# GNN kernel: an on-chip sortedness test of the edge list, a conditional reordering path across SP, DVE and Pool, and seven last-edge tables instead of four

A Trainium2 kernel in raw Bass, reviewed for correctness before it was run.

## The reference

~~~python
import numpy as np
import jax
import jax.numpy as jnp
def _softmax(x, axis=-1):
    return jax.nn.softmax(x, axis=axis)
def _gelu(x):
    return jax.nn.gelu(x, approximate=True)
def _silu(x):
    return jax.nn.silu(x)
def _sigmoid(x):
    return jax.nn.sigmoid(x)
def _layernorm(x, axis=-1, eps=1e-05):
    m = jnp.mean(x, axis=axis, keepdims=True)
    v = jnp.var(x, axis=axis, keepdims=True)
    return (x - m) / jnp.sqrt(v + eps)
def _scatter_add(tgt, idx, src, axis=0):
    return tgt.at[idx].add(src)
def _segment_sum(src, seg, n):
    return jax.ops.segment_sum(src, seg, n)
kernel_name = 'mk_gnn_resnorm_d2_gnn_r64_e41d4e'
def setup_inputs(seed: int=0):
    np.random.seed(seed)
    _w = jnp.asarray
    def _rec_inputs():
        import jax
        import jax.numpy as jnp
        _gk = jax.random.key(seed)
        x = -0.0005121 + 1.001 * jax.random.normal(jax.random.fold_in(_gk, 1), (100000, 32), jnp.float32)
        src = jax.random.randint(jax.random.fold_in(_gk, 2), (50000,), 0, 100000, jnp.int32)
        dst = jnp.minimum((100000 * jax.random.uniform(jax.random.fold_in(_gk, 3), (50000,)) ** 2.0).astype(jnp.int32), 99999)
        _o = jnp.argsort(dst, stable=True)
        src = src[_o]
        dst = dst[_o]
        edge_attr_32 = jax.random.uniform(jax.random.fold_in(_gk, 12), (50000, 32), jnp.float32, 0.0, 1)
        edge_weight = jax.random.uniform(jax.random.fold_in(_gk, 14), (50000,), jnp.float32, 0.0, 0.999999)
        node_vec = jax.random.uniform(jax.random.fold_in(_gk, 15), (100000,), jnp.float32, 0.0, 1)
        node_vec_n2 = jax.random.uniform(jax.random.fold_in(_gk, 16), (100000,), jnp.float32, 0.0, 1)
        node_vec_n3 = jax.random.uniform(jax.random.fold_in(_gk, 17), (100000,), jnp.float32, 0.0, 1)
        return (x, src, dst, edge_attr_32, edge_weight, node_vec, node_vec_n2, node_vec_n3)
    x, src, dst, edge_attr_32, edge_weight, node_vec, node_vec_n2, node_vec_n3 = _rec_inputs()
    def _L0_gnn_setup():
        import jax, jax.numpy as jnp
        import numpy as np
        N = 100000
        E = 25000
        DIMS = [32, 32, 32]
        K = 3
        NEG_SLOPE = 0.01
        EPS = 1e-05
        def _gcn_norm(src, dst, w, n):
            deg = jax.ops.segment_sum(w, dst, num_segments=n)
            dinv = jnp.where(deg > 0, jax.lax.rsqrt(deg), 0.0)
            return dinv[src] * w * dinv[dst]
        def _tagconv(x, src, dst, norm, W, b, n):
            out = x @ W[0]
            h = x
            for k in range(1, W.shape[0]):
                h = jax.ops.segment_sum(norm[:, None] * h[src], dst, num_segments=n)
                out = out + h @ W[k]
            return out + b
        def _batchnorm_nodes(x, gamma, beta):
            mu = jnp.mean(x, axis=1, keepdims=True)
            var = jnp.mean((x - mu) ** 2, axis=1, keepdims=True)
            return (x - mu) * jax.lax.rsqrt(var + EPS) * gamma[:, None] + beta[:, None]
        key = jax.random.key(seed)
        ks = jax.random.split(key, 8)
        x = jax.random.normal(ks[0], (N, DIMS[0]), jnp.float32)
        edge_index = jax.random.randint(ks[1], (2, E), 0, N, jnp.int64)
        edge_weights = jax.random.uniform(ks[2], (E,), jnp.float32)
        feature_mask = jax.random.uniform(ks[3], (N,), jnp.float32)
        W0 = jax.random.normal(ks[4], (K + 1, DIMS[0], DIMS[1]), jnp.float32) / np.float32(np.sqrt(DIMS[0]))
        b0 = jnp.zeros((DIMS[1],), jnp.float32)
        W1 = jax.random.normal(ks[5], (K + 1, DIMS[1], DIMS[2]), jnp.float32) / np.float32(np.sqrt(DIMS[1]))
        b1 = jnp.zeros((DIMS[2],), jnp.float32)
        gamma0 = jnp.ones((N,), jnp.float32)
        beta0 = jnp.zeros((N,), jnp.float32)
        return dict(x=x, edge_index=edge_index, edge_weights=edge_weights, feature_mask=feature_mask, W0=W0, b0=b0, W1=W1, b1=b1, gamma0=gamma0, beta0=beta0)
    _L0_gnn_all = _L0_gnn_setup()
    _L0_gnn_in = {k: v for k, v in _L0_gnn_all.items() if k in ('W0', 'b0', 'W1', 'b1')}
    del _L0_gnn_all
    def _L1_gnn_setup():
        import jax, jax.numpy as jnp
        import numpy as np
        N_NODES = 100000
        N_EDGES = 25000
        D_FEAT = 32
        key = jax.random.key(seed)
        k1, k2, k3, k4 = jax.random.split(key, 4)
        rel = jax.random.normal(k1, (N_NODES, D_FEAT), dtype=jnp.float32)
        pattern = jax.random.uniform(k2, (N_EDGES, D_FEAT), dtype=jnp.float32)
        src = jax.random.randint(k3, (N_EDGES,), 0, N_NODES, dtype=jnp.int64)
        dst = jax.random.randint(k4, (N_EDGES,), 0, N_NODES, dtype=jnp.int64)
        return {'rel': rel, 'pattern': pattern, 'src': src, 'dst': dst}
    _L1_gnn_all = _L1_gnn_setup()
    _L1_gnn_in = {k: v for k, v in _L1_gnn_all.items() if k in ()}
    del _L1_gnn_all
    return {'x': x, 'src': src, 'dst': dst, 'edge_attr_32': edge_attr_32, 'edge_weight': edge_weight, 'node_vec': node_vec, 'node_vec_n2': node_vec_n2, 'node_vec_n3': node_vec_n3, 'L0_gnn_W0': _L0_gnn_in['W0'], 'L0_gnn_b0': _L0_gnn_in['b0'], 'L0_gnn_W1': _L0_gnn_in['W1'], 'L0_gnn_b1': _L0_gnn_in['b1']}
def reference(x, src, dst, edge_attr_32, edge_weight, node_vec, node_vec_n2, node_vec_n3, L0_gnn_W0, L0_gnn_b0, L0_gnn_W1, L0_gnn_b1):
    import jax
    import jax.numpy as jnp
    def _L0_gnn_ref(x, edge_index, edge_weights, feature_mask, W0, b0, W1, b1, gamma0, beta0):
        import jax, jax.numpy as jnp
        import numpy as np
        N = 100000
        E = 25000
        DIMS = [32, 32, 32]
        K = 3
        NEG_SLOPE = 0.01
        EPS = 1e-05
        def _gcn_norm(src, dst, w, n):
            deg = jax.ops.segment_sum(w, dst, num_segments=n)
            dinv = jnp.where(deg > 0, jax.lax.rsqrt(deg), 0.0)
            return dinv[src] * w * dinv[dst]
        def _tagconv(x, src, dst, norm, W, b, n):
            out = x @ W[0]
            h = x
            for k in range(1, W.shape[0]):
                h = jax.ops.segment_sum(norm[:, None] * h[src], dst, num_segments=n)
                out = out + h @ W[k]
            return out + b
        def _batchnorm_nodes(x, gamma, beta):
            mu = jnp.mean(x, axis=1, keepdims=True)
            var = jnp.mean((x - mu) ** 2, axis=1, keepdims=True)
            return (x - mu) * jax.lax.rsqrt(var + EPS) * gamma[:, None] + beta[:, None]
        src, dst = (edge_index[0], edge_index[1])
        norm = _gcn_norm(src, dst, edge_weights, N)
        out = _tagconv(x, src, dst, norm, W0, b0, N)
        out = _batchnorm_nodes(out, gamma0, beta0)
        out = jnp.where(out > 0, out, NEG_SLOPE * out)
        out = _tagconv(out, src, dst, norm, W1, b1, N)
        return out * feature_mask[:, None]
    def _L1_gnn_ref(rel, pattern, src, dst):
        import jax, jax.numpy as jnp
        import numpy as np
        N_NODES = 100000
        N_EDGES = 25000
        D_FEAT = 32
        msg = rel[src] * pattern
        sums = jax.ops.segment_sum(msg, dst, num_segments=N_NODES)
        deg = jax.ops.segment_sum(jnp.ones((msg.shape[0],), msg.dtype), dst, num_segments=N_NODES)
        h_N = sums / jnp.maximum(deg, 1.0)[:, None]
        return h_N + rel
    edge_index = jnp.stack([src, dst])
    x = _layernorm(x + _L0_gnn_ref(x, edge_index, edge_weight, node_vec, L0_gnn_W0, L0_gnn_b0, L0_gnn_W1, L0_gnn_b1, node_vec_n2, node_vec_n3), axis=-1)
    x = _layernorm(x + _L1_gnn_ref(x, edge_attr_32, src, dst), axis=-1)
    return x
_drawn_inputs = setup_inputs
def setup_inputs(seed=0):
    import zlib
    import numpy as np
    out = dict(_drawn_inputs(seed))
    spreads = {'L0_gnn_b0': (0.0, 0.29), 'L0_gnn_b1': (0.0, 0.1)}
    factors = {}
    for name, (base, spread) in spreads.items():
        noise = np.random.default_rng([zlib.crc32(name.encode()), seed]).standard_normal(out[name].shape)
        drawn = base * np.exp(spread * noise) if base else spread * noise
        out[name] = jnp.asarray(drawn.astype(out[name].dtype))
    for name, factor in factors.items():
        out[name] = (out[name] * factor).astype(out[name].dtype)
    return out
~~~

## The kernel before

This version passed the check below.

Parts that the change does not touch are left out, as marked.

~~~python
import concourse.bass as bass
from concourse import mybir
from contextlib import ExitStack
F32 = mybir.dt.float32
I32 = mybir.dt.int32
ALU = mybir.AluOpType
ACT = mybir.ActivationFunctionType
AX = mybir.AxisListType
P = 128
N = 100000
E = 50000
D = 32
HOPS = 3
EPS = 1e-5
SLOPE = 0.01
J = 392
EP = P * J
EB = 28
JC = 400
CB = 8
CN = JC // (2 * CB)
JX = JC + 2 * CB
NB = 56
NBLK = 14
NP = P * NB * NBLK
LASTP, LASTC = (N - (NBLK - 1) * P * NB) // NB, (N - (NBLK - 1) * P * NB) % NB
ITS = 7
PADV = 200000.0
TROWS = P * JC
LT = 4
ST = 2
PER = 16 * CB // ST
LEAD = 6
HT = 20
GC = 4
def gnn_program(nc, x, src, dst, attr, weight, nv, gamma, beta, W0, b0, W1, b1, out):
    ctx = ExitStack()
    with ctx:
        def sb(name, shape, dt=F32):
            return ctx.enter_context(nc.sbuf_tensor(name, shape, dt))
        def sem(name):
            return ctx.enter_context(nc.semaphore(name))
        def sems(name):
            return [sem(f"{name}{s}") for s in range(2)]
        def dram(name, shape, dt=F32):
            return nc.dram_tensor(name, shape, dt, kind="Internal").ap()
        e_src = dram("e_src", (EP,), I32)
        e_dst = dram("e_dst", (EP,), I32)
        e_w = dram("e_w", (EP,))
        e_attr = dram("e_attr", (EP, D))
        node_lasts = [dram(f"node_lasts{k}", (NP + P, 1)) for k in range(LT)]
        node_last = dram("node_last", (NP + P, 1))
        edge_info = dram("edge_info", (1 + EP, 2))
        node_sum = [dram(f"node_sum{k}", (NP + P, D)) for k in range(ST)]
        agg_sum = [dram(f"agg_sum{k}", (NP + P, D)) for k in range(ST)]
        x_cent = dram("x_cent", (NP, D))
        node_tab = dram("node_tab", (NP, D))
        hop_tab = [dram(f"hop_tab{k}", (1 + TROWS + P, D)) for k in range(HOPS - 1)]
        ident = sb("ident", [P, P])
        cmat = sb("cmat", [P, P])
        before = sb("before", [P, P])
        after = sb("after", [P, P])
        ones = sb("ones", [P, J])
        zeros = sb("zeros", [P, (NP + P) // P])
        col_i = sb("col_i", [P, JC])
        part_c = sb("part_c", [P, 4])
        padi = sb("padi", [1, P * J - E], I32)
        bd = sb("bd", [P, 2 * (HOPS + 1) * P])
        brow = sb("brow", [1, 2 * 512])
        e_i = sb("e_i", [P, 2, J], I32)
        same = sb("same", [P, J])
        rcnt = sb("rcnt", [P, J])
        sidx = sb("sidx", [P, J], I32)
        mat = sb("mat", [P, P])
        sm = sb("sm", [P, 48])
        ci32 = sb("ci32", [P, 4], I32)
        w1 = sb("w1", [P, JX])
        w2 = sb("w2", [P, JX])
        gidx = sb("gidx", [P, JX], I32)
        srcc = sb("srcc", [P, JX], I32)
        ridx = sb("ridx", [P, JX], I32)
        uidx = sb("uidx", [P, JX], I32)
# ... lines 83 to 96 left out
        W = NB * D
# ... lines 98 to 112 left out
        at = [0, 4 * W]
        def early(s, *shape, dt=F32):
            n = 1
            for d in shape:
# ... lines 117 to 129 left out
        t_f = early(0, JC)
        lb = early(0, 4 * P)
        live = early(0, JC)
        d_e = early(1, J)
        w_e = early(1, J)
        edge_no = early(1, J)
        last = early(1, J)
        head = early(1, J)
        deg = early(1, J)
        cnt = early(1, J)
        ddst = early(1, J)
        rv = early(1, J)
        eg = early(1, JX, 2)
        ei = early(1, J, 2)
        mat2 = early(1, P)
        lasts = [work[:, t * (NP + P) // P:(t + 1) * (NP + P) // P] for t in range(LT)]
        xt = [sb(f"xt{i}", [P, 4 * P]) for i in range(2)]
        gb = [sb(f"gb{s}", [P, 2 * NB]) for s in range(2)]
        st = [sb(f"st{s}", [P, 2 * NB]) for s in range(2)]
        ps_t = [ctx.enter_context(nc.psum_tensor(f"ps_t{i}", [P, 512], F32)) for i in range(2)]
        ps_o = [ctx.enter_context(nc.psum_tensor(f"ps_o{i}", [P, 512], F32)) for i in range(2)]
        ps_x = [ctx.enter_context(nc.psum_tensor(f"ps_x{i}", [P, 512], F32)) for i in range(2)]
        ps_b = ctx.enter_context(nc.psum_tensor("ps_b", [P, 512], F32))
        ps_c = ctx.enter_context(nc.psum_tensor("ps_c", [P, 512], F32))
        def b_split(t, r):
            return t.rearrange("(a b) -> a b", a=r)
        def ev(t):
            return t.rearrange("(p j) -> p j", p=P)
        attr_v = e_attr.rearrange("(p j) f -> p (j f)", p=P)
        def hop_rows(k):
            return hop_tab[k][1:1 + TROWS, :].rearrange("(p j) f -> p (j f)", p=P)
# ... lines 161 to 172 left out
        def zero_block(eng, t, it, s):
            h = W // 4
            eng.dma_start(node_rows(t, it * 2 + s).rearrange("p (a b) -> p a b", a=4),
                          zeros[:, 0:h].unsqueeze(1).to_broadcast([P, 4, h])).then_inc(big0, 16)
        phase_done = sem("phase_done")
        phase_no = {}
        def phase_end(eng, name):
            phase_no[name] = phase_no.get(name, 0) + 1
            eng.drain().then_inc(phase_done, 1)
            eng.wait_ge(phase_done, 5 * phase_no[name])
        def so_far(round, turns, it, per, more, extra=0):
            at = it * per + more + round * extra
            return at if round == 0 else turns * (round * per) + at
        class Chain:
# ... lines 187 to 195 left out
            def end(self):
                self.per = self.n
        def rolled(eng, count, body, upto=None, last_apart=0):
            body(0)
            with eng.Fori(1, count - last_apart) as it:
                if upto is None:
                    body(it)
                else:
                    with eng.If(it < upto):
                        body(it)
            for it in range(count - last_apart, count):
                body(it)
        def first(it):
            return isinstance(it, int) and it == 0
        copied = sem("copied")
        zeroed = sem("zeroed")
        tabs0 = sem("tabs0")
        big0 = sem("big0")
        consts = sem("consts")
        loaded = sem("loaded")
        cols_ready = sem("cols_ready")
        spread = sem("spread")
        info_out = sem("info_out")
        wts = sem("wts")
        wts_done = sem("wts_done")
        consts_ready = sem("consts_ready")
        bd0 = sem("bd0")
        act_own = sem("act_own")
        root_in = sem("root_in")
        root_out = sem("root_out")
        lasts_in = sem("lasts_in")
# ... lines 227 to 238 left out
        fold_chain = []
        rs = dict(staged=sems("rstg"), scattered=[sem(f"rsct{t}") for t in range(LT)])
        rg = dict(staged=sems("gstg"), gathered=sems("ggat"))
        eg_s = dict(staged=sems("estg"), gathered=sems("egat"))
        a0 = dict(xl=sems("a0x"), xst=sems("a0s"), tr=sem("a0t"), cp=sem("a0c"), mm=sem("a0m"), ev=sem("a0e"))
        dense = [dict(ul=sems(f"dul{i}_"), cen=sem(f"dce{i}"), sq=sem(f"dsq{i}"), var=sem(f"dva{i}"),
                      both=sem(f"dbo{i}"), root=sem(f"dro{i}"), done=sem(f"ddn{i}"), stored=sems(f"dst{i}_"),
                      chain=f"dch{i}") for i in range(3)]
        dense[0].update(scaled=sem("dsc0"), shifted=sem("dsh0"))
        bs = dict(tr=sem("btr"), cp=sem("bcp"), mm=sem("bmm"), ev=sem("bev"))
        xc_in = sems("xc_in")
        centred = sem("centred")
        ls = dict(attr=sems("lat"), gathered=sems("lga"), staged=sems("lst"), masked=sems("lmk"), scanned=sem("lsc"),
                  ready=sems("lrd"), scattered=sems("lsx"), carried=sem("lca"))
        block = ctx.enter_context(nc.Block())
        def hop_sp(sp, h, n):
            q, k = hs, h % (HOPS - 1)
            def body(it):
                for s in range(2):
                    sp.wait_ge(q["rowed"], so_far(h, n, it, 2, s + 1))
                    sp.dma_start(hop_rows(k)[:, bass.ds(it * (2 * CB * D) + s * CB * D, CB * D)],
                                 r_[s][:, 0:CB * D]).then_inc(q["written"][s], 16)
            rolled(sp, CN, body, n)
        def hop_act(act, h, n):
            q, k = hs, h % (HOPS - 1)
            idx = srcc if k == 0 else ridx
            def stage(it, s):
                col = it * (2 * CB) + s * CB
                nc.scalar.copy(istage[s][:, 0:CB], idx[:, bass.ds(col, CB)]).then_inc(q["staged"][s], 1)
                nc.scalar.copy(fj(m_[s], CB + 1),
                               over_f(maskc[:, bass.ds(it * (2 * (CB + 1)) + s * (CB + 1), CB + 1)])
# ... lines 270 to 280 left out
        def hop_dve(dve, h, n):
            q, k = hs, h % (HOPS - 1)
            wt = w1 if k == 0 else w2
            ch = hop_chain[0]
            nc.vector.memset(s_[1][:, 0:D * (CB + 1)], 0.0).then_inc(q["carried"], 1)
            dve.wait_ge(q["carried"], 2 * h + 1)
            def body(it):
# ... lines 288 to 301 left out
            dve.wait_ge(spread, spread_no[f"h{h}"])
            nc.vector.tensor_copy(carry[:, :], ps_c[:, 0:D]).then_inc(q["carried"], 1)
        def hop_pe(pe, h, n):
            q = hs
            pe.wait_ge(q["scanned"], n * (2 * (h + 1)))
            nc.tensor.matmul(ps_c[:, 0:D], matc[:, :], fj(s_[1], CB + 1)[:, :, CB], start=True, stop=True
                             ).then_inc(spread, 1)
        def scatter(pool, tabs, idx, data, done, it, s, j, per, round=0, turns=0):
            k = len(tabs)
            before_it = (s * per + j) // k
# ... lines 312 to 314 left out
            pool.indirect_dma_start(out=tabs[j % k], out_offset=bass.IndirectOffsetOnAxis(ap=idx, axis=0),
                                    in_=data, in_offset=None).then_inc(done[j % k], 16)
        def hop_pool(pool, h, n):
            q, k = hs, h % (HOPS - 1)
# ... lines 319 to 333 left out
            pool.indirect_dma_start(out=hop_tab[k], out_offset=bass.IndirectOffsetOnAxis(ap=ci32[:, 1:2], axis=0),
                                    in_=carry[:, :], in_offset=None, compute_op=ALU.add).then_inc(fixed, 16)
            nfix[0] += 1
            pool.wait_ge(fixed, 16 * nfix[0])
# ... lines 338 to 347 left out
        def fold_sp(sp, c, n):
            q = fs
            def body(it):
                for s in range(2):
                    if not first(it):
                        sp.wait_ge(q["transposed"], so_far(c, n, it, 4, s * 2 - 2))
                    for k in range(HOPS - 1):
                        sp.dma_start(tl_[s][:, k * CB * D:(k + 1) * CB * D],
                                     hop_rows(k)[:, bass.ds(it * (2 * CB * D) + s * CB * D, CB * D)]
                                     ).then_inc(q["loaded"][s], 16)
            rolled(sp, CN, body, n)
        def fold_act(act, c, n):
# ... lines 360 to 366 left out
            def body(it):
                for s in range(2):
# ... lines 369 to 377 left out
                    for g in range(2):
                        act.wait_ge(q["transposed"], so_far(c, n, it, 4, s * 2 + g + 1))
                        if not (first(it) and s == 0):
                            act.wait_ge(q["mult"], so_far(c, n, it, 4, s * 2 + g - 1))
                        nc.scalar.copy(tt_[g][:, :], ps_t[g][:, 0:HOPS * P]).then_inc(q["copied"], 1)
            for s in range(2):
                stage(0, s)
            rolled(act, CN, body, n)
        def fold_pe(pe, c, n):
            q = fs
            def body(it):
                for s in range(2):
                    pe.wait_ge(q["loaded"][s], so_far(c, n, it, 16 * (HOPS - 1), 16 * (HOPS - 1)))
                    pe.wait_ge(q["rowed"], so_far(c, n, it, 2, s + 1))
                    for g in range(2):
                        if not (first(it) and s == 0):
                            pe.wait_ge(q["copied"], so_far(c, n, it, 4, s * 2 + g - 1))
                        for k in range(HOPS):
                            of = hb_[s][:, g * P:(g + 1) * P] if k == HOPS - 1 else \
# ... lines 397 to 401 left out
                    for g in range(2):
                        pe.wait_ge(q["copied"], so_far(c, n, it, 4, s * 2 + g + 1))
                        for k in range(HOPS):
                            ins = nc.tensor.matmul(ps_o[s][:, g * P:(g + 1) * P], tt_[g][:, k * P:(k + 1) * P],
# ... lines 406 to 416 left out
        def fold_dve(dve, c, n):
            q = fs
            ch = fold_chain[0]
            nc.vector.memset(s_[1][:, 0:D * (CB + 1)], 0.0).then_inc(q["carried"], 1)
            dve.wait_ge(q["carried"], 3 * c + 1)
            def body(it):
# ... lines 423 to 445 left out
            dve.wait_ge(spread, spread_no[f"f{c}"])
            nc.vector.tensor_copy(tt_[0][0:D, 0:P], ps_c[0:D, 0:P]).then_inc(q["carried"], 1)
            dve.wait_ge(spread, spread_no[f"f{c}"] + 1)
            nc.vector.tensor_scalar(carry[:, :], ps_b[:, 0:D], sdh[:, 0:1], None, ALU.mult).then_inc(q["carried"], 1)
# ... lines 450 to 482 left out
        PARTS = [4, 4, 4, 2]
        def prod_pe(pe, q, have, c, last_apart=0, centre=False):
            def body(it):
                for s in range(2):
                    rows_in = have(it, s)
                    at = 0
                    for i, m in enumerate(PARTS):
# ... lines 490 to 498 left out
                        if not (first(it) and s == 0 and i < 2):
                            pe.wait_ge(q["ev"], no - 1)
                        for g in range(m):
                            to = ps_o[i % 2][:, g * P:(g + 1) * P]
# ... lines 503 to 514 left out
        def prod_act(act, q, it, s):
            for i, m in enumerate(PARTS):
# ... lines 517 to 520 left out
                nc.scalar.copy(xt[i % 2][:, 0:m * P], ps_t[i % 2][:, 0:m * P]).then_inc(q["cp"], 1)
        def x_load(eng, it, s, to, done):
            if isinstance(it, int) and it == ITS - 1 and s == 1:
                b = NBLK - 1
# ... lines 525 to 529 left out
            else:
                eng.dma_start(to, node_rows(x, it * 2 + s)).then_inc(done, 16)
        def final(it, s):
            return isinstance(it, int) and it == ITS - 1 and s == 1
        def dense_sp(sp, i):
# ... lines 535 to 558 left out
            def store(it, s):
# ... lines 560 to 563 left out
                elif i == 1:
                    sp.dma_start(node_rows(node_tab, b), nd[:, bass.ds(b * W, W)]).then_inc(q["stored"][s], 16)
                elif final(it, s):
                    n0 = b * P * NB
# ... lines 568 to 584 left out
        def dense_act(act, i):
            q = dense[i]
            def body(it):
# ... lines 588 to 590 left out
                for s in range(2):
                    act.wait_ge(q["var"], it * 2 + s + 1)
                    nc.scalar.activation(st[s][:, NB:2 * NB], st[s][:, NB:2 * NB], ACT.Sqrt).then_inc(q["root"], 1)
                if i == 0:
                    for s in range(2):
# ... lines 596 to 615 left out
        def dense_dve(dve, i):
            q = dense[i]
            ch = Chain(dve, q["chain"])
            def body(it):
                ch.begin(it)
                for s in range(2):
# ... lines 622 to 625 left out
                    if not first(it) and i == 0:
                        dve.wait_ge(bs["tr"], (it * 2 + s - 1) * 4)
                    dve.wait_ge(q["both"], it * 4 + 2 * s + 2 if i == 1 else b + 1)
                    if i == 2:
                        nc.vector.scalar_tensor_tensor(cb[s], blk, 2.0, ub[s], ALU.mult, ALU.add
                                                       ).then_inc(q["cen"], 1)
                    elif i == 0:
                        nc.vector.tensor_tensor(cb[s], blk, ub[s], ALU.add).then_inc(q["cen"], 1)
                    else:
                        ch.link(nc.vector.tensor_tensor(cb[s], blk, ub[s], ALU.add))
                        dve.wait_ge(xc_in[s], it * 16 + 16)
                        nc.vector.tensor_tensor(cb[s], cb[s], sq[s], ALU.add).then_inc(q["cen"], 1)
                for s in range(2):
                    b = it * 2 + s
# ... lines 640 to 643 left out
                for s in range(2):
# ... lines 645 to 647 left out
                    if i == 0:
                        dve.wait_ge(gb_in[s], it * 32 + 32 + (32 if final(it, s) else 0))
                        ch.link(nc.vector.tensor_tensor(st[s][:, NB:2 * NB], st[s][:, NB:2 * NB], gb[s][:, 0:NB],
                                                        ALU.mult))
                    to = nd[:, bass.ds(b * W, W)] if i == 1 else cb[s]
                    nc.vector.tensor_tensor(rows(to), rows(cb[s]), over_row(st[s][:, NB:2 * NB]), ALU.mult
                                            ).then_inc(q["scaled"] if i == 0 else q["done"], 1)
                if i == 0:
                    for s in range(2):
# ... lines 657 to 659 left out
                    for s in range(2):
                        o = 0
                        for p, m in enumerate(PARTS):
                            dve.wait_ge(bs["mm"], it * 8 + s * 4 + p + 1)
                            mc = m * GC
                            nc.vector.tensor_tensor(
                                rows(nd[:, bass.ds((it * 2 + s) * W + o * D, mc * D)]), rows(ps_o[p % 2][:, 0:m * P]),
                                over_row(nvs[:, bass.ds((it * 2 + s) * NB + o, mc)]), ALU.mult).then_inc(bs["ev"], 1)
                            o += mc
                ch.end()
            rolled(dve, ITS, body, last_apart=int(i < 1))
        @block.sync
        def _(sp):
            for a, b, r in ((e_src, src, 16), (e_dst, dst, 16), (e_w, weight, 16)):
                sp.dma_start(b_split(a[0:E], r), b_split(b, r)).then_inc(copied, 16)
            sp.wait_ge(zeroed, 2)
            pad = EP - E
            sp.dma_start(e_src[E:EP].rearrange("(a b) -> a b", a=1), zeros[0:1, 0:pad].bitcast(I32)).then_inc(copied, 16)
            sp.dma_start(e_dst[E:EP].rearrange("(a b) -> a b", a=1), padi[:, :]).then_inc(copied, 16)
            sp.dma_start(e_w[E:EP].rearrange("(a b) -> a b", a=1), zeros[0:1, 0:pad]).then_inc(copied, 16)
            for t in range(LT):
                sp.dma_start(node_lasts[t].rearrange("(p a) b -> p (a b)", p=P), zeros[:, :]).then_inc(tabs0, 16)
            sp.dma_start(edge_info[0:1, :], zeros[0:1, 0:2]).then_inc(tabs0, 16)
            for k in range(HOPS - 1):
                sp.dma_start(hop_tab[k][0:1, :], zeros[0:1, 0:D]).then_inc(tabs0, 16)
                sp.dma_start(hop_tab[k][1 + TROWS:, :], zeros[:, 0:D]).then_inc(tabs0, 16)
            sp.wait_ge(copied, 16 * 6)
            sp.dma_start(e_i[:, 0, :], ev(e_src)).then_inc(loaded, 16)
            sp.dma_start(e_i[:, 1, :], ev(e_dst)).then_inc(loaded, 16)
            sp.dma_start(w_e[:, :], ev(e_w)).then_inc(loaded, 16)
            sp.wait_ge(tabs0, 16 * (LT + 1 + 2 * (HOPS - 1)))
            phase_end(sp, "sp")
            def load(it, s):
                if not first(it):
                    sp.wait_ge(a0["xst"][s], it * 16)
                x_load(sp, it, s, xb[s], a0["xl"][s])
            def body(it):
                for s in range(2):
                    sp.wait_ge(a0["ev"], it * 8 + s * 4 + 4)
                    sp.sem_inc(sp_step, 1)
                    sp.dma_start(node_rows(x_cent, it * 2 + s), xb[s]).then_inc(a0["xst"][s], 16)
                    for t in node_sum:
                        zero_block(sp, t, it, s)
                    if not (isinstance(it, int) and it == ITS - 1):
                        load(it + 1, s)
            for s in range(2):
# ... lines 706 to 710 left out
            for t in range(LT):
                sp.dma_start(lasts[t], node_lasts[t].rearrange("(p a) b -> p (a b)", p=P)).then_inc(lasts_in, 16)
            sp.wait_ge(lasts_sum, LT)
            sp.dma_start(node_last.rearrange("(p a) b -> p (a b)", p=P), lasts[0]).then_inc(lasts_in, 16)
            sp.wait_ge(lasts_in, 16 * (LT + 1))
            phase_end(sp, "sp")
            def body(it):
                for s in range(2):
                    sp.wait_ge(rg["gathered"][s], it * (16 * EB) + 16 * EB)
                    sp.sem_inc(sp_step, 1)
                    for t in agg_sum:
                        zero_block(sp, t, it, s)
                    for k in range(HOPS - 1):
                        zc = JC * D // NBLK // 4 * 4
                        sp.dma_start(hop_rows(k)[:, bass.ds((it * 2 + s) * zc, zc)].rearrange("p (a b) -> p a b", a=2),
                                     zeros[:, 0:zc // 2].unsqueeze(1).to_broadcast([P, 2, zc // 2])
                                     ).then_inc(big0, 16)
            rolled(sp, ITS, body)
            zc = JC * D // NBLK // 4 * 4
            for k in range(HOPS - 1):
                sp.dma_start(hop_rows(k)[:, NBLK * zc:], zeros[:, 0:JC * D - NBLK * zc]).then_inc(big0, 16)
            for t in node_sum + agg_sum:
                sp.dma_start(t[NP:, :], zeros[:, 0:D]).then_inc(big0, 16)
            phase_end(sp, "sp")
            sp.dma_start(e_attr[0:E, :].rearrange("(a b) f -> a (b f)", a=16),
                         attr.rearrange("(a b) f -> a (b f)", a=16)).then_inc(big0, 16)
            sp.dma_start(e_attr[E:EP, :].rearrange("(p a) f -> p (a f)", a=2), zeros[0:(EP - E) // 2, 0:2 * D]
                         ).then_inc(big0, 16)
            sp.wait_ge(big0, 16 * (NBLK * (2 * ST + HOPS - 1) + HOPS - 1 + 2 * ST + 2))
            phase_end(sp, "sp")
            sp.dma_start(edge_info[1:1 + EP, :].rearrange("(p j) b -> p (j b)", p=P),
                         ei.rearrange("p j b -> p (j b)")).then_inc(info_out, 16)
            sp.wait_ge(info_out, 16)
            phase_end(sp, "sp")
            n = sp.value_load(n_it[0:1, 0:1], min_val=2, max_val=CN)
            phase_end(sp, "sp")
            phase_end(sp, "sp")
            for c in range(2):
                for k in range(HOPS - 1):
                    hop_sp(sp, c * (HOPS - 1) + k, n)
                    phase_end(sp, "sp")
                fold_sp(sp, c, n)
                phase_end(sp, "sp")
                dense_sp(sp, c)
                phase_end(sp, "sp")
            def body(it):
                for s in range(2):
                    if not first(it):
                        sp.wait_ge(ls["scanned"], it * 2 + s - 1)
                    sp.dma_start(a_[s], attr_v[:, bass.ds((it * 2 + s) * EB * D, EB * D)]).then_inc(ls["attr"][s], 16)
            rolled(sp, ITS, body)
            phase_end(sp, "sp")
# ... lines 763 to 765 left out
        def _(pool):
            pool.memset(ident[:, :], 0.0).then_inc(consts, 1)
            pool.memset(before[:, :], 1.0).then_inc(consts, 1)
            pool.memset(after[:, :], 1.0).then_inc(consts, 1)
            pool.wait_ge(consts, 3)
            pool.affine_select(out=ident[:, :], in_=ident[:, :], compare_op=ALU.not_equal, fill=1.0, base=0,
                               pattern=[[-1, P]], channel_multiplier=1)
            pool.affine_select(out=before[:, :], in_=before[:, :], compare_op=ALU.is_gt, fill=0.0, base=0,
                               pattern=[[1, P]], channel_multiplier=-1)
            pool.affine_select(out=after[:, :], in_=after[:, :], compare_op=ALU.is_gt, fill=0.0, base=0,
                               pattern=[[-1, P]], channel_multiplier=1)
            pool.iota(col_i[:, :], [[1, JC]], base=1, channel_multiplier=0, allow_small_or_imprecise_dtypes=True)
            pool.iota(edge_no[:, :], [[1, J]], base=1, channel_multiplier=J, allow_small_or_imprecise_dtypes=True)
            for i, (b, m) in enumerate(((N, 1), (1 + TROWS, 1), (0, JC), (0, J))):
                pool.iota(part_c[:, i:i + 1], [[0, 1]], base=b, channel_multiplier=m,
                          allow_small_or_imprecise_dtypes=True)
            pool.drain().then_inc(consts_ready, 1)
            phase_end(pool, "pool")
            def body(it):
                for s in range(2):
                    pool.wait_ge(rs["staged"][s], it * 2 + 2)
                    pool.sem_inc(pool_step, 1)
                    for j in range(EB):
                        scatter(pool, node_lasts, istage[s][:, j:j + 1], st[s][:, j:j + 1],
                                rs["scattered"], it, s, j, EB)
            rolled(pool, ITS, body)
            for t in range(LT):
                pool.wait_ge(rs["scattered"][t], ITS * 2 * EB // LT * 16)
            phase_end(pool, "pool")
            phase_end(pool, "pool")
            def body(it):
                for s in range(2):
                    pool.wait_ge(rg["staged"][s], it + 1)
# ... lines 799 to 854 left out
            for t in range(ST):
                pool.wait_ge(ls["scattered"][t], ITS * 2 * EB // ST * 16)
            pool.wait_ge(ls["carried"], 1)
            pool.indirect_dma_start(out=agg_sum[0], out_offset=bass.IndirectOffsetOnAxis(ap=ci32[:, 0:1], axis=0),
                                    in_=carry[:, :], in_offset=None, compute_op=ALU.add).then_inc(fixed, 16)
            nfix[0] += 1
            pool.wait_ge(fixed, 16 * nfix[0])
# ... lines 862 to 865 left out
        def _(act):
# ... lines 867 to 885 left out
            def body(it):
                for s in range(2):
                    if not first(it):
                        for t in range(LT):
                            act.wait_ge(rs["scattered"][t], (it * 2 + s - 1) * (EB // LT * 16))
                    nc.scalar.copy(istage[s][:, :], sidx[:, bass.ds((it * 2 + s) * EB, EB)]).then_inc(rs["staged"][s], 1)
                    nc.scalar.copy(st[s][:, 0:EB], edge_no[:, bass.ds((it * 2 + s) * EB, EB)]
                                   ).then_inc(rs["staged"][s], 1)
# ... lines 894 to 897 left out
            def stage(it, s):
                nc.scalar.copy(istage[s][:, :], e_i[:, 0, bass.ds((it * 2 + s) * EB, EB)]).then_inc(rg["staged"][s], 1)
            def body(it):
                for s in range(2):
                    act.wait_ge(rg["gathered"][s], it * (16 * EB) + 16 * EB)
                    nc.scalar.copy(rv[:, bass.ds((it * 2 + s) * EB, EB)], st[s][:, 0:EB]).then_inc(act_own, 1)
                    act.wait_ge(act_own, it * 2 + s + 1)
                    if not (isinstance(it, int) and it == ITS - 1):
# ... lines 906 to 915 left out
            def stage2(it, s):
                nc.scalar.copy(istage[s][:, 0:CB], gidx[:, bass.ds((it * 2 + s) * CB, CB)]).then_inc(eg_s["staged"][s], 1)
            def body(it):
                for s in range(2):
                    act.wait_ge(eg_s["gathered"][s], it * (16 * CB) + 16 * CB)
                    nc.scalar.copy(eg[:, bass.ds((it * 2 + s) * CB, CB), :],
                                   st[s][:, 0:2 * CB].rearrange("p (j b) -> p j b", b=2)).then_inc(act_own, 1)
                    act.wait_ge(act_own, it * 2 + s + 1 + NBLK)
                    stage2(it + 1, s)
            for s in range(2):
# ... lines 926 to 939 left out
            def stage3(it, s):
                nc.scalar.copy(istage[s][:, :], e_i[:, 0, bass.ds((it * 2 + s) * EB, EB)]).then_inc(ls["staged"][s], 1)
                nc.scalar.copy(fj(m_[s], EB + 1),
                               over_f(maske[:, bass.ds((it * 2 + s) * (EB + 1), EB + 1)])).then_inc(ls["masked"][s], 1)
            def body(it):
                for s in range(2):
                    act.wait_ge(ls["scanned"], it * 2 + s + 1)
                    if not first(it):
                        for t in range(ST):
                            act.wait_ge(ls["scattered"][t], (it * 2 + s - 1) * (16 * EB // ST))
                    nc.scalar.copy(eidx_[s][:, :], sidx[:, bass.ds((it * 2 + s) * EB, EB)]).then_inc(ls["ready"][s], 1)
                    if not (isinstance(it, int) and it == ITS - 1):
                        stage3(it + 1, s)
            for s in range(2):
                stage3(0, s)
            rolled(act, ITS, body, last_apart=1)
            phase_end(act, "act")
            dense_act(act, 2)
            phase_end(act, "act")
        @block.tensor
        def _(pe):
            pe.wait_ge(consts_ready, 1)
            pe.wait_ge(cols_ready, 1)
            for i in range(2):
                ins = nc.tensor.matmul(ps_b[:, i * P:(i + 1) * P], lb[:, i * P:(i + 1) * P], ident[:, :],
                                       start=True, stop=True)
            ins.then_inc(spread, 1)
            pe.wait_ge(cols_ready, 2)
            nc.tensor.matmul(ps_c[:, 0:2], mat[:, :], sm[:, 2:4], start=True, stop=True).then_inc(spread, 1)
            pe.wait_ge(cols_ready, 3)
            nc.tensor.matmul(ps_c[:, 2:3], mat2[:, :], sm[:, 10:11], start=True, stop=True).then_inc(spread, 1)
            phase_end(pe, "pe")
            def have(it, s):
                if isinstance(it, int) and it == ITS - 1 and s == 1:
                    pe.wait_ge(a0["xl"][s], ITS * 16 + 16)
                else:
                    pe.wait_ge(a0["xl"][s], it * 16 + 16)
# ... lines 977 to 992 left out
            for c in range(2):
# ... lines 994 to 1003 left out
                phase_end(pe, "pe")
            pe.wait_ge(ls["scanned"], NBLK)
            nc.tensor.matmul(ps_c[:, 0:D], mat[:, :], fj(s_[1], EB + 1)[:, :, EB], start=True, stop=True
                             ).then_inc(spread, 1)
# ... lines 1008 to 1010 left out
        def _(dve):
            ch = Chain(dve, "dve_chain")
            V = nc.vector
# ... lines 1014 to 1017 left out
            def cp(o, a):
                ch.link(V.tensor_copy(o, a))
            def red(o, a, op=ALU.add):
                ch.link(V.tensor_reduce(o, a, AX.X, op))
            def rsqrt0(o, a, tmp, no):
# ... lines 1023 to 1030 left out
            FIRST, LAST, PD, PC, CD, CC, CONT, HV, CF, T0, DEGEND, RCH, INITR = range(13)
            POS, FC, LC, CNT, CARP, CONTC, HVC, CFC = range(16, 24)
            V.memset(zeros[:, :], 0.0).then_inc(zeroed, 1)
            V.memset(padi[:, :], int(PADV)).then_inc(zeroed, 1)
            V.memset(ones[:, :], 1.0)
            V.memset(bd[:, :], 0.0).then_inc(bd0, 1)
            V.memset(nvs[:, :], 0.0).then_inc(bd0, 1)
            for t in (gidx, srcc, ridx, uidx):
                V.memset(t[:, JC:JX], 0)
            V.memset(w1[:, JC:JX], 0.0)
            V.memset(w2[:, JC:JX], 0.0)
            V.memset(eg[:, :, :], 0.0)
            V.memset(maskc[:, :], 0.0)
            V.memset(maske[:, :], 0.0)
            ch.link(V.memset(same[:, 0:1], 1.0))
            dve.wait_ge(loaded, 48)
            dve.wait_ge(consts_ready, 1)
            cp(d_e[:, :], e_i[:, 1, :])
            tt(same[:, 1:J], d_e[:, 1:J], d_e[:, 0:J - 1], ALU.is_equal)
            cp(c_(FIRST), d_e[:, 0:1])
            cp(c_(LAST), d_e[:, J - 1:J])
            cp(lb[:, 0:P], c_(FIRST).to_broadcast([P, P]))
            V.tensor_copy(lb[:, P:2 * P], c_(LAST).to_broadcast([P, P])).then_inc(cols_ready, 1)
            cp(maske[:, 0:(J // EB) * (EB + 1)].rearrange("p (b j) -> p b j", j=EB + 1)[:, :, 1:EB + 1],
               same[:, :].rearrange("p (b j) -> p b j", j=EB))
            ch.link(V.tensor_tensor_scan(deg[:, :], same[:, :], w_e[:, :], 0.0, ALU.mult, ALU.add))
            ch.link(V.tensor_tensor_scan(cnt[:, :], same[:, :], ones[:, :], 0.0, ALU.mult, ALU.add))
            cp(c_(PD), deg[:, J - 1:J])
            cp(c_(PC), cnt[:, J - 1:J])
            dve.wait_ge(spread, spread_no["r1"])
            ch.link(V.scalar_tensor_tensor(mat[:, :], ps_b[:, 0:P], c_(LAST), before[:, :], ALU.is_equal, ALU.mult))
            V.scalar_tensor_tensor(mat2[:, :], ps_b[:, P:2 * P], c_(FIRST), after[:, :], ALU.is_equal, ALU.mult
                                   ).then_inc(cols_ready, 1)
# ... lines 1064 to 1113 left out
            def body(it):
                for s in range(2):
                    o = 0
                    for i, m in enumerate(PARTS):
                        dve.wait_ge(a0["mm"], it * 8 + s * 4 + i + 1)
                        V.tensor_copy(nd[:, bass.ds((it * 2 + s) * W + o, m * P)], ps_o[i % 2][:, 0:m * P])
                        V.tensor_copy(xb[s][:, o:o + m * P], ps_x[i % 2][:, 0:m * P]).then_inc(a0["ev"], 1)
                        o += m * P
            rolled(dve, ITS, body)
            phase_end(dve, "dve")
            dve.wait_ge(lasts_in, 16 * LT)
            for t in range(1, LT):
                V.tensor_tensor(lasts[0], lasts[0], lasts[t], ALU.add).then_inc(lasts_sum, 1)
# ... lines 1127 to 1285 left out
_INS = ["x", "src", "dst", "edge_attr_32", "edge_weight", "node_vec",
        "node_vec_n2", "node_vec_n3",
        "L0_gnn_W0", "L0_gnn_b0", "L0_gnn_W1", "L0_gnn_b1"]
def kernel(**inputs):
# ... lines 1290 to 1294 left out
    for name in _INS:
        a = np.ascontiguousarray(inputs[name])
        arrays[f"in_{name}"] = a
        args.append(nc.dram_tensor(f"in_{name}", a.shape, mybir.dt.from_np(a.dtype), kind="ExternalInput").ap())
    args.append(nc.dram_tensor("out_rows", (N, D), F32, kind="ExternalOutput").ap())
# ... lines 1300 to 1303 left out
~~~

## The change

The kernel no longer relies on the caller to sort edges by destination. It compares every destination with its successor, sums the descents across partitions with a matmul, and branches on the count on SP, DVE and Pool. If any descent exists, it ranks all edges, scatters sources, destinations, weights and attributes to their ranked rows, and reloads them. The last-edge scatter is also spread over seven tables, so that more indirect writes can be in flight.

~~~diff
--- before.py
+++ after.py
@@ -26,9 +26,9 @@
 LASTP, LASTC = (N - (NBLK - 1) * P * NB) // NB, (N - (NBLK - 1) * P * NB) % NB
 ITS = 7
 PADV = 200000.0
 TROWS = P * JC
-LT = 4
+LT = 7
 ST = 2
 PER = 16 * CB // ST
 LEAD = 6
 HT = 20
@@ -44,11 +44,12 @@
             return [sem(f"{name}{s}") for s in range(2)]
         def dram(name, shape, dt=F32):
             return nc.dram_tensor(name, shape, dt, kind="Internal").ap()
         e_src = dram("e_src", (EP,), I32)
-        e_dst = dram("e_dst", (EP,), I32)
+        e_dst = dram("e_dst", (EP + 1,), I32)
         e_w = dram("e_w", (EP,))
         e_attr = dram("e_attr", (EP, D))
+        u_attr = dram("u_attr", (EP, D))
         node_lasts = [dram(f"node_lasts{k}", (NP + P, 1)) for k in range(LT)]
         node_last = dram("node_last", (NP + P, 1))
         edge_info = dram("edge_info", (1 + EP, 2))
         node_sum = [dram(f"node_sum{k}", (NP + P, D)) for k in range(ST)]
@@ -63,9 +64,9 @@
         ones = sb("ones", [P, J])
         zeros = sb("zeros", [P, (NP + P) // P])
         col_i = sb("col_i", [P, JC])
         part_c = sb("part_c", [P, 4])
-        padi = sb("padi", [1, P * J - E], I32)
+        padi = sb("padi", [1, EP + 1 - E], I32)
         bd = sb("bd", [P, 2 * (HOPS + 1) * P])
         brow = sb("brow", [1, 2 * 512])
         e_i = sb("e_i", [P, 2, J], I32)
         same = sb("same", [P, J])
@@ -141,8 +142,17 @@
         rv = early(1, J)
         eg = early(1, JX, 2)
         ei = early(1, J, 2)
         mat2 = early(1, P)
+        OB = 14
+        pairs = nd[:, 0:OB * J].rearrange("p (a b) -> p a b", b=J)
+        pairs2 = nd[:, OB * J:2 * OB * J].rearrange("p (a b) -> p a b", b=J)
+        o_at = 2 * OB * J
+        rank, less, d_tie, row_f = [nd[:, o_at + i * J:o_at + (i + 1) * J] for i in range(4)]
+        row_i = nd[:, o_at + 4 * J:o_at + 5 * J].bitcast(I32)
+        rank_i = nd[:, o_at + 5 * J:o_at + 6 * J].bitcast(I32)
+        o_attr = nd[:, o_at + 6 * J:o_at + 6 * J + EB * D]
+        d_next = rv.bitcast(I32)
         lasts = [work[:, t * (NP + P) // P:(t + 1) * (NP + P) // P] for t in range(LT)]
         xt = [sb(f"xt{i}", [P, 4 * P]) for i in range(2)]
         gb = [sb(f"gb{s}", [P, 2 * NB]) for s in range(2)]
         st = [sb(f"st{s}", [P, 2 * NB]) for s in range(2)]
@@ -207,8 +217,17 @@
                 body(it)
         def first(it):
             return isinstance(it, int) and it == 0
         copied = sem("copied")
+        order_seen = sem("order_seen")
+        row_in = sem("row_in")
+        row_used = sem("row_used")
+        o_loaded = sem("o_loaded")
+        o_staged = sem("o_staged")
+        o_moved = sem("o_moved")
+        o_block = sem("o_block")
+        attr_in = sem("attr_in")
+        reloaded = sem("reloaded")
         zeroed = sem("zeroed")
         tabs0 = sem("tabs0")
         big0 = sem("big0")
         consts = sem("consts")
@@ -250,8 +269,99 @@
         centred = sem("centred")
         ls = dict(attr=sems("lat"), gathered=sems("lga"), staged=sems("lst"), masked=sems("lmk"), scanned=sem("lsc"),
                   ready=sems("lrd"), scattered=sems("lsx"), carried=sem("lca"))
         block = ctx.enter_context(nc.Block())
+        def attr_copy(sp, to):
+            sp.dma_start(to[0:E, :].rearrange("(a b) f -> a (b f)", a=16),
+                         attr.rearrange("(a b) f -> a (b f)", a=16)).then_inc(attr_in, 16)
+            sp.dma_start(to[E:EP, :].rearrange("(p a) f -> p (a f)", a=2), zeros[0:(EP - E) // 2, 0:2 * D]
+                         ).then_inc(attr_in, 16)
+            sp.wait_ge(attr_in, 32)
+        def order_sp(sp):
+            attr_copy(sp, u_attr)
+            def body(r):
+                if not first(r):
+                    sp.wait_ge(row_used, r)
+                    sp.sem_inc(sp_step, 1)
+                sp.dma_start(row_i, e_dst[bass.ds(r * J, J)].rearrange("(a b) -> a b", a=1).to_broadcast([P, J])
+                             ).then_inc(row_in, 16)
+            rolled(sp, P, body)
+            def body(b):
+                if not first(b):
+                    sp.wait_ge(o_block, b)
+                    sp.sem_inc(sp_step, 1)
+                sp.dma_start(o_attr, u_attr.rearrange("(p j) f -> p (j f)", p=P)[:, bass.ds(b * (EB * D), EB * D)]
+                             ).then_inc(o_loaded, 16)
+            rolled(sp, NBLK, body)
+            sp.wait_ge(o_block, NBLK)
+            sp.dma_start(e_i[:, 0, :], ev(e_src)).then_inc(reloaded, 16)
+            sp.dma_start(e_i[:, 1, :], ev(e_dst[0:EP])).then_inc(reloaded, 16)
+            sp.dma_start(w_e[:, :], ev(e_w)).then_inc(reloaded, 16)
+        def order_dve(dve):
+            V = nc.vector
+            V.tensor_copy(sm[:, 24:25], part_c[:, 3:4])
+            V.memset(rank, 0.0)
+            dve.drain()
+            def compare(to, a, b, op, b_cols):
+                V.tensor_tensor(to, a.unsqueeze(1).to_broadcast([P, OB, J]),
+                                b[:, b_cols * OB:(b_cols + 1) * OB].unsqueeze(2).to_broadcast([P, OB, J]), op)
+            def body(r):
+                dve.wait_ge(row_in, r * 16 + 16)
+                V.tensor_copy(row_f, row_i)
+                V.tensor_scalar(sm[:, 25:26], sm[:, 24:25], 0.5, 0.5, ALU.is_gt, ALU.mult)
+                dve.drain()
+                V.tensor_scalar(d_tie, d_e[:, :], sm[:, 25:26], None, ALU.add)
+                V.tensor_scalar(sm[:, 24:25], sm[:, 24:25], float(-J), None, ALU.add)
+                dve.drain()
+                for b in range(J // OB):
+                    compare(pairs, row_f, d_tie, ALU.is_lt, b)
+                    dve.drain()
+                    V.tensor_reduce(less[:, b * OB:(b + 1) * OB], pairs, AX.X, ALU.add)
+                    dve.drain()
+                V.tensor_tensor(rank, rank, less, ALU.add)
+                dve.drain().then_inc(row_used, 1)
+            rolled(dve, P, body)
+            for b in range(J // OB):
+                compare(pairs, d_e[:, :], d_e, ALU.is_equal, b)
+                compare(pairs2, col_i[:, 0:J], col_i, ALU.is_lt, b)
+                dve.drain()
+                V.tensor_tensor(pairs, pairs, pairs2, ALU.mult)
+                dve.drain()
+                V.tensor_reduce(less[:, b * OB:(b + 1) * OB], pairs, AX.X, ALU.add)
+                dve.drain()
+            V.tensor_tensor(rank, rank, less, ALU.add)
+            dve.drain()
+            V.tensor_copy(rank_i, rank)
+            dve.drain()
+            def body(b):
+                if not first(b):
+                    dve.wait_ge(o_block, b)
+                cols = bass.ds(b * EB, EB)
+                V.tensor_copy(istage[0][:, :], rank_i[:, cols])
+                V.tensor_copy(istage[1][:, :], e_i[:, 0, cols])
+                V.tensor_copy(eidx_[0][:, :], e_i[:, 1, cols])
+                V.tensor_copy(st[0][:, 0:EB], w_e[:, cols])
+                dve.drain().then_inc(o_staged, 1)
+            rolled(dve, NBLK, body)
+            dve.wait_ge(reloaded, 48)
+            V.tensor_copy(d_e[:, :], e_i[:, 1, :])
+            dve.drain()
+        def order_pool(pool):
+            def body(b):
+                pool.wait_ge(o_staged, b + 1)
+                pool.wait_ge(o_loaded, b * 16 + 16)
+                pool.sem_inc(pool_step, 1)
+                for j in range(EB):
+                    for to, data in ((e_src, istage[1][:, j:j + 1]), (e_dst[0:EP], eidx_[0][:, j:j + 1]),
+                                     (e_w, st[0][:, j:j + 1]), (e_attr, o_attr[:, j * D:(j + 1) * D])):
+                        pool.indirect_dma_start(
+                            out=to if data.shape[1] == D else to.rearrange("(a b) -> a b", b=1),
+                            out_offset=bass.IndirectOffsetOnAxis(ap=istage[0][:, j:j + 1], axis=0),
+                            in_=data, in_offset=None).then_inc(o_moved, 16)
+                    pool.wait_ge(o_moved, b * (64 * EB) + 64 * (j + 1))
+                    pool.sem_inc(pool_step, 1)
+                pool.sem_inc(o_block, 1)
+            rolled(pool, NBLK, body)
         def hop_sp(sp, h, n):
             q, k = hs, h % (HOPS - 1)
             def body(it):
                 for s in range(2):
@@ -674,9 +784,9 @@
                 sp.dma_start(b_split(a[0:E], r), b_split(b, r)).then_inc(copied, 16)
             sp.wait_ge(zeroed, 2)
             pad = EP - E
             sp.dma_start(e_src[E:EP].rearrange("(a b) -> a b", a=1), zeros[0:1, 0:pad].bitcast(I32)).then_inc(copied, 16)
-            sp.dma_start(e_dst[E:EP].rearrange("(a b) -> a b", a=1), padi[:, :]).then_inc(copied, 16)
+            sp.dma_start(e_dst[E:EP + 1].rearrange("(a b) -> a b", a=1), padi[:, :]).then_inc(copied, 16)
             sp.dma_start(e_w[E:EP].rearrange("(a b) -> a b", a=1), zeros[0:1, 0:pad]).then_inc(copied, 16)
             for t in range(LT):
                 sp.dma_start(node_lasts[t].rearrange("(p a) b -> p (a b)", p=P), zeros[:, :]).then_inc(tabs0, 16)
             sp.dma_start(edge_info[0:1, :], zeros[0:1, 0:2]).then_inc(tabs0, 16)
@@ -684,10 +794,15 @@
                 sp.dma_start(hop_tab[k][0:1, :], zeros[0:1, 0:D]).then_inc(tabs0, 16)
                 sp.dma_start(hop_tab[k][1 + TROWS:, :], zeros[:, 0:D]).then_inc(tabs0, 16)
             sp.wait_ge(copied, 16 * 6)
             sp.dma_start(e_i[:, 0, :], ev(e_src)).then_inc(loaded, 16)
-            sp.dma_start(e_i[:, 1, :], ev(e_dst)).then_inc(loaded, 16)
+            sp.dma_start(e_i[:, 1, :], ev(e_dst[0:EP])).then_inc(loaded, 16)
+            sp.dma_start(d_next, ev(e_dst[1:EP + 1])).then_inc(loaded, 16)
             sp.dma_start(w_e[:, :], ev(e_w)).then_inc(loaded, 16)
+            sp.wait_ge(order_seen, 3)
+            unsorted = sp.value_load(ci32[0:1, 3:4], min_val=0, max_val=EP)
+            with sp.If(unsorted > 0):
+                order_sp(sp)
             sp.wait_ge(tabs0, 16 * (LT + 1 + 2 * (HOPS - 1)))
             phase_end(sp, "sp")
             def load(it, s):
                 if not first(it):
@@ -731,13 +846,11 @@
                 sp.dma_start(hop_rows(k)[:, NBLK * zc:], zeros[:, 0:JC * D - NBLK * zc]).then_inc(big0, 16)
             for t in node_sum + agg_sum:
                 sp.dma_start(t[NP:, :], zeros[:, 0:D]).then_inc(big0, 16)
             phase_end(sp, "sp")
-            sp.dma_start(e_attr[0:E, :].rearrange("(a b) f -> a (b f)", a=16),
-                         attr.rearrange("(a b) f -> a (b f)", a=16)).then_inc(big0, 16)
-            sp.dma_start(e_attr[E:EP, :].rearrange("(p a) f -> p (a f)", a=2), zeros[0:(EP - E) // 2, 0:2 * D]
-                         ).then_inc(big0, 16)
-            sp.wait_ge(big0, 16 * (NBLK * (2 * ST + HOPS - 1) + HOPS - 1 + 2 * ST + 2))
+            with sp.If(unsorted < 1):
+                attr_copy(sp, e_attr)
+            sp.wait_ge(big0, 16 * (NBLK * (2 * ST + HOPS - 1) + HOPS - 1 + 2 * ST))
             phase_end(sp, "sp")
             sp.dma_start(edge_info[1:1 + EP, :].rearrange("(p j) b -> p (j b)", p=P),
                          ei.rearrange("p j b -> p (j b)")).then_inc(info_out, 16)
             sp.wait_ge(info_out, 16)
@@ -779,8 +892,12 @@
             for i, (b, m) in enumerate(((N, 1), (1 + TROWS, 1), (0, JC), (0, J))):
                 pool.iota(part_c[:, i:i + 1], [[0, 1]], base=b, channel_multiplier=m,
                           allow_small_or_imprecise_dtypes=True)
             pool.drain().then_inc(consts_ready, 1)
+            pool.wait_ge(order_seen, 3)
+            unsorted = pool.value_load(ci32[0:1, 3:4], min_val=0, max_val=EP)
+            with pool.If(unsorted > 0):
+                order_pool(pool)
             phase_end(pool, "pool")
             def body(it):
                 for s in range(2):
                     pool.wait_ge(rs["staged"][s], it * 2 + 2)
@@ -957,8 +1074,11 @@
             dense_act(act, 2)
             phase_end(act, "act")
         @block.tensor
         def _(pe):
+            pe.wait_ge(order_seen, 1)
+            nc.tensor.matmul(ps_c[0:1, 0:1], sm[:, 9:10], ones[:, 0:1], start=True, stop=True
+                             ).then_inc(order_seen, 1)
             pe.wait_ge(consts_ready, 1)
             pe.wait_ge(cols_ready, 1)
             for i in range(2):
                 ins = nc.tensor.matmul(ps_b[:, i * P:(i + 1) * P], lb[:, i * P:(i + 1) * P], ident[:, :],
@@ -1042,11 +1162,21 @@
             V.memset(eg[:, :, :], 0.0)
             V.memset(maskc[:, :], 0.0)
             V.memset(maske[:, :], 0.0)
             ch.link(V.memset(same[:, 0:1], 1.0))
-            dve.wait_ge(loaded, 48)
+            dve.wait_ge(loaded, 64)
+            cp(d_e[:, :], e_i[:, 1, :])
+            cp(t_f[:, 0:J], d_next)
+            tt(t_e[:, 0:J], d_e[:, :], t_f[:, 0:J], ALU.is_gt)
+            red(c_(T0), t_e[:, 0:J])
+            dve.sem_inc(order_seen, 1)
+            dve.wait_ge(order_seen, 2)
+            cp(ci32[0:1, 3:4], ps_c[0:1, 0:1])
+            dve.sem_inc(order_seen, 1)
+            unsorted = dve.value_load(ci32[0:1, 3:4], min_val=0, max_val=EP)
             dve.wait_ge(consts_ready, 1)
-            cp(d_e[:, :], e_i[:, 1, :])
+            with dve.If(unsorted > 0):
+                order_dve(dve)
             tt(same[:, 1:J], d_e[:, 1:J], d_e[:, 0:J - 1], ALU.is_equal)
             cp(c_(FIRST), d_e[:, 0:1])
             cp(c_(LAST), d_e[:, J - 1:J])
             cp(lb[:, 0:P], c_(FIRST).to_broadcast([P, P]))
~~~

## The check

The check is the build for the chip, then a run in the instruction-level simulator with its race detector on. The run must end, and the outputs must be finite and agree with the reference within bounds. The ways it can end:

A. it passes
B. a data race: two accesses to the same memory (SBUF, PSUM or DRAM) that nothing orders, a PSUM bank conflict among them
C. a semaphore race: a wait that different increments can meet, or an increment or clear that is not ordered with a wait and can change what the wait sees
D. deadlock or hang: instructions wait on each other for ever, whether the build finds the cycle, the simulator stops, or the run times out
E. NaN or inf turns up in an output or on the way
F. wrong values: finite, but they differ from the reference by more than the check allows
G. a read of memory that was never written or still holds another tile's data, or an access out of bounds
H. the build refuses the kernel: no space, an operand or instruction that the hardware rules do not allow, or a check of the builder such as low-precision accumulation
I. the chip stops the program with an error

## The review, before the run

**Which branch runs.** `setup_inputs` sorts `dst` with a stable argsort. `padi` now has EP+1−E = 177 entries of 200000, so `e_dst[EP]` is defined and the last edge's successor is 200000. Every `is_gt` gives 0, the count is 0, all three `If(unsorted > 0)` are skipped and `If(unsorted < 1)` runs. The reordering path only has to build.

**The order_seen handshake.** DVE increments to 1 after `red(c_(T0), ...)`. PE waits for 1 and its matmul raises it to 2. DVE waits for 2, copies to `ci32` and raises it to 3. SP and Pool wait for 3. Each increment follows the previous one, so no wait can be met by a different set.
- `dve.sem_inc` is sequencer-only; the Trainium skill's "PSUM — Partial Sum Buffer" page warns that such an increment does not prove completion. `red` and `cp` go through `ch.link`, whose body is not shown. Its uses between dependent instructions imply that it waits for completion.
- T0 is index 9, matching `sm[:, 9:10]`.
- `ones` is memset without an increment, but before linked DVE instructions. The earlier version already relied on that order within DVE.

**PSUM.** The new matmul writes `ps_c[0:1, 0:1]` with `start=True`. PE next writes `ps_c` after `cols_ready` reaches 2, which DVE signals after copying the count out. There is no bank overlap and no stale accumulation.

**loaded and d_next.** Four DMAs give 64, matching `wait_ge(loaded, 64)`. `d_next` aliases `rv`, first written otherwise by ACT in a later phase. `ev(e_dst[1:EP + 1])` has EP = 128·392 elements, in bounds.

**Deadlock.** DVE's test needs only `loaded`; SP needs `zeroed` before that, which DVE gives first. The wait for `consts_ready` comes later, and Pool signals it before waiting on `order_seen`. There is no cycle, and no `phase_end` lies in a branch.

**big0 and attr_in.** Two attribute DMAs leave `big0`, and the wait loses its `+ 2`. The rest is 14·(4+2)+2+4 = 90 DMAs, as issued. `attr_copy` waits for 32 on its own semaphore, and later phases order the readers of `e_attr`.

**LT = 7.** 28 is divisible by 7, so each table gets 4 scatters per block and 56 in all: `ITS * 2 * EB // LT * 16` = 896. ACT's reuse wait becomes 64 per block, which is consistent. Table zeroing, `lasts_in` and `lasts_sum` use LT. Seven slices of 785 columns end at 5495, below 4·W = 7168 where the second `early` group starts. `d_e`, `deg` and the rest of that group are untouched.

**Building the skipped path.** `nd` aliases end at 13328 + 896 = 14224 of the 25088 columns implied by its use. `row_i` reads stop at 127·392+392 = EP. The scatter data types match their tables. Dynamic slices, `value_load`, `If` and `Fori` already occur, though a `Fori` inside an `If` is new. Twelve semaphores are added. `padi` grows by one word.

**Numerics.** Counts are exact in fp32. The sorted path then uses the same values as before. The sum of seven tables has one contributor for a real node.

**Least trusted.** `lasts` now reaches 5495 instead of 3140 in the first half of `work`. A hidden `early(0, ...)` tensor live across that phase would be overwritten. The visible members are temporaries or seem to be used later, and the tensor shown to need early initialisation (`eg`) sits in the second group. `ci32[:, 3:4]` must likewise be free; only columns 0 and 1 are visibly used elsewhere.

A 0.81, B 0.04, C 0.03, D 0.02, E 0.01, F 0.03, G 0.01, H 0.04, I 0.01

Forecast: A.

## The result

The version passed the check.

## Which parts matter

Each of these was run through the same check:

- the change without its part at lines 678 to 690 (from `sp.dma_start(e_dst[E:EP].rearrange("(a b) -> a b", a=1), padi[:, :]).t`) of the kernel before: was refused by the build ("AssertionError: in_.size() = 177, out.size() = 176 in_.shape = (1, 177), out.shape = (1, 176) /   line 1425, in kernel: gnn_program(nc, *args) /   line 781, in gnn_program: @block.sync")
- the change without its part at lines 961 to 1048 (from `pe.wait_ge(consts_ready, 1)`) of the kernel before: failed with a semaphore race ("SemaphoreRace: DVE (I-8266) waits for semaphore $115 loaded >= 48, which can be met by SP (I-72) (incremented it to 16), SP (I-73) (incremented it to 32), SP (I-74) (incremented it to 48) and also by SP (I-73) (incremented it to 32), SP (I-74) (incremented it to 48), SP (I-75) (incremented it to 64): on hardware the wait may pass after either.")

## Why

The version passed, so the task is to show what holds each risky place together. Two runs with a part left out decide two of them. The rest is read from the code.

**The `loaded` count.** SP now issues four loads on this semaphore: the two halves of `e_i`, then `d_next`, then `w_e`. DVE waits with `dve.wait_ge(loaded, 64)`, which needs all four. The run without the part at lines 961 to 1048, which also drops PE's matmul and DVE's descent test, kept the old wait of 48. It failed with a semaphore race, because loads one to three or loads two to four could meet it. Waiting for the full total is what makes the wait unambiguous.

**The extra word of `e_dst`.** The last padded entry, `e_dst[EP - 1]`, is compared with `e_dst[EP]`. That word exists because `e_dst` has EP + 1 entries and `padi` has 177, written through `e_dst[E:EP + 1]`. The run without the part at lines 678 to 690 sent the 177 values to the old 176-entry slice and was refused by the build. Both entries hold the pad value 200000, so that comparison is never a descent, and the last real edge is followed by a pad, which exceeds every node number.

**The `order_seen` sequence.** DVE raises it to 1 after the reduction, PE's matmul to 2, and DVE to 3 after `cp(ci32[0:1, 3:4], ps_c[0:1, 0:1])`. Each step waits for the one before, so SP and Pool at 3 read a finished count. Had PE lacked its wait for 1, its matmul could have read column 9 of `sm` too early (not run).

**Branch agreement.** The input has `dst` sorted, so the count is 0. SP, DVE and Pool read the same word and all skip the reordering. SP then fills `e_attr` under `with sp.If(unsorted < 1):` and waits for 32 on `attr_in`, which only `attr_copy` increments.

**`big0`.** The two attribute DMAs moved to `attr_in`, and the wait lost its `+ 2`. What remains is 14·6 + 2 + 4 = 90 DMAs, or 1440. Keeping the old term would have asked for 1472 and left SP waiting for ever (not run).

**Seven tables.** EB = 28 divides by 7, so each table gets 4 scatters per block, 56 in all, and reaches 896. With eight tables, `j % k` would give tables 4 to 7 only 3 scatters per block. Over the 14 blocks that makes 672, below the 784 that the final wait asks for (not run). The seven slices of `work` end at column 5495, below 7168, where the second group of early tensors starts. Fourteen tables would have reached 10990, inside that group (not run).

**PSUM reuse.** The count uses `ps_c[0:1, 0:1]`. PE's next write there waits for `cols_ready` at 2, which DVE raises after it has copied the count out.

**Not settled.** If the check draws its edges from `setup_inputs`, as printed, the reordering path is built but never entered, so its ranking and scatters are not run. `Chain.link`, the body of `early` and some users of `work` are left out. For those the pass is the only evidence.

## On a chip

The Trainium skill's "PSUM — Partial Sum Buffer" page says that a sequencer instruction waits only for dispatch of earlier work, so `dve.sem_inc(order_seen, 1)` is safe on a chip only if `ch.link` waits for completion; that body is left out above. The code also leaves the reordering path without any run on sorted edges, in the simulator or on a chip.

## The review in hindsight

The forecast was right. The deciding step was to note that `setup_inputs` sorts `dst` and that `padi` defines the last successor, so all `If(unsorted > 0)` blocks are skipped. That reduced the work to counts that could be checked. It counted "Four DMAs give 64, matching `wait_ge(loaded, 64)`", and the run with the old wait confirms that this line was needed. It also found the 177 entries that the other run depends on.

One sentence adds little. For `ones` it wrote that the earlier version "already relied on that order within DVE", but the new reader is PE. What carries that read are two other statements of the review: the memset stands before linked DVE instructions, and PE waits for `order_seen` at 1, which DVE raises after them. The conclusion stands.

The reordering path was checked mainly for building. That suits this input, but it says little about edges in another order.

## What to carry to other kernels

When a buffer grows by one word, look at each DMA that moves the whole buffer and match the slice at its other end: here the build refused 177 values sent to a 176-entry slice. When a change adds a data-dependent branch, work out which side the test input takes, because a pass vouches for the values of that side only.
